# A change to a kernel

A Trainium2 kernel in raw Bass. Each change is traced through the code before it is run; then its result is given, and at the end why.

## The inputs

The reference program's inputs, by name, type and shape:

~~~text
L0_attn_hidden_states: float32 [2, 512, 256]
L0_attn_in_proj_w: float32 [256, 1344]
L0_attn_conv_w: float32 [768, 4]
L0_attn_conv_b: float32 [768]
L0_attn_A_log: float32 [64]
L0_attn_D: float32 [64]
L0_attn_dt_bias: float32 [64]
L0_attn_norm_w: float32 [512]
L0_attn_out_proj_w: float32 [512, 256]
L0_ffn_A: float32 [8, 64, 256]
L0_ffn_Bw: float32 [8, 256, 64]
L0_ffn_Wg: float32 [8, 256]
L1_attn_w_q: float32 [256, 2048]
L1_attn_b_q: float32 [2048]
L1_attn_w_down: float32 [256, 64]
L1_attn_b_down: float32 [64]
L1_attn_w_up: float32 [64, 1024]
L1_attn_b_up: float32 [1024]
L1_attn_w_o: float32 [2048, 256]
L1_attn_b_o: float32 [256]
L1_attn_qn_w: float32 [128]
L1_attn_kn_w: float32 [128]
L1_attn_gate_w: float32 [16, 128, 128]
L1_attn_gate_b: float32 [16, 128]
L1_ffn_router_w: float32 [32, 256]
L1_ffn_e_bias: float32 [32]
L1_ffn_W_gate: float32 [32, 256, 128]
L1_ffn_W_up: float32 [32, 256, 128]
L1_ffn_W_down: float32 [32, 128, 256]
L1_ffn_shared_gate: float32 [256, 256]
L1_ffn_shared_up: float32 [256, 256]
L1_ffn_shared_down: float32 [256, 256]
~~~

## The kernel

This version passes the check below. Parts that the changes do not touch are left out, as marked.

~~~python
from contextlib import ExitStack
import numpy as np
import concourse.bass as bass
from concourse import mybir
F32 = mybir.dt.float32
U32 = mybir.dt.uint32
ALU = mybir.AluOpType
ACT = mybir.ActivationFunctionType
AX = mybir.AxisListType
P = 128
BATCH, SEQ, DM = 2, 512, 256
NT = BATCH * SEQ
TILES = NT // P
HALVES = NT // 512
KD = DM // P
TPH = TILES // HALVES
INTER, HEADS, PDIM, NSTATE, KCONV = 512, 64, 8, 128, 4
# ... lines 18 to 20 left out
Q = 32
# ... lines 22 to 26 left out
AH, HD, NKV, LATENT = 16, 128, 4, 64
KVG = AH // NKV
QKH = AH + NKV
SEL_TOPK, SEL_DIM = 64, 64
SOFTCAP = 30.0
SLOPE = [2.0 ** (-8.0 * (h + 1) / AH) for h in range(AH)]
KEY_COL = [0, 512, 1024, 896]
NCOL = 1280
VW = HD + 1
LATER, TAKEN, FAR = -1e30, -3e38, -1e30
NE, NG, TKG, TOPK, MSCALE = 32, 8, 3, 4, 2.5
CAP = -(-5 * NT // (4 * NE))
SLOTS = NE * CAP
ST = SLOTS // P
EG = 8
EI = 128
LN_EPS = 1e-5
SEMAPHORES = 256
class Signal:
    def __init__(self, ctx, nc, name):
        self.sem = ctx.enter_context(nc.semaphore(name))
        self.n = 0
    def by(self, ins):
        ins.then_inc(self.sem, 1)
        self.n += 1
    def then_wait(self, eng, ins):
        self.by(ins)
        eng.wait_ge(self.sem, self.n)
def spread(ap, axis, n):
    a = ap.unsqueeze(axis)
    shape = list(a.shape)
    shape[axis] = n
# ... lines 59 to 64 stand in the diff
    return dram.rearrange("(k p) n -> p k n", p=P)
def transpose_rows(pe, nc, m, bank, ready, done):
    for h in range(HALVES):
        for k in range(KD):
            for j in range(TPH):
# ... lines 70 to 80 left out
def project_and_convolve(nc, m, a):
    with ExitStack() as ctx:
        sig = lambda name: Signal(ctx, nc, "proj_" + name)
        sb = lambda name, shape: ctx.enter_context(nc.sbuf_tensor("proj_" + name, shape, F32))
# ... lines 85 to 109 left out
        with nc.Block() as block:
            @block.sync
            def _(sp):
                sp.dma_start(m.ident[:, :], a["c_ident"]).then_inc(x_in.sem, 16)
                for h in range(HALVES):
                    sp.dma_start(m.x[:, TPH * h:TPH * (h + 1), :],
                                 rows(a["x"])[:, TPH * h:TPH * (h + 1), :]).then_inc(x_in.sem, 16)
# ... lines 117 to 131 left out
            def _(pool):
# ... lines 133 to 140 left out
                pool.dma_start(m.d_row[:, :], a["L0_attn_D"].partition_broadcast(P)).then_inc(m.const_in.sem, 16)
# ... lines 142 to 174 left out
            def _(sc):
# ... lines 176 to 198 left out
                for n, ct in enumerate(order):
# ... lines 200 to 202 left out
                    nc.scalar.activation(lin[:, n % 2, :], acc[:, n % 2, :], ACT.Identity, scale=0.5,
                                         bias=hb[:, ct:ct + 1])
                    lin_th.by(nc.scalar.activation(th[:, n % 2, :], acc[:, n % 2, :], ACT.Tanh, scale=0.5,
                                                   bias=hb[:, ct:ct + 1]))
# ... lines 207 to 255 left out
def within_chunks(nc, m, a):
    with ExitStack() as ctx:
        sig = lambda name: Signal(ctx, nc, "chunk_" + name)
        sb = lambda name, shape: ctx.enter_context(nc.sbuf_tensor("chunk_" + name, shape, F32))
# ... lines 260 to 272 left out
        with nc.Block() as block:
# ... lines 274 to 319 left out
            def _(sc):
# ... lines 321 to 327 left out
                def intra_out(i):
                    sc.wait_ge(intra_ps.sem, i + 1)
                    src = m.ps[0:Q, 4:8, :].rearrange("t b (h g d) -> t b h g d", g=G, d=PDIM)
                    for g in range(G):
                        dst = m.xc[Q * g:Q * (g + 1), 0:4, P * i:P * (i + 1)]
# ... lines 333 to 383 left out
def carry_states(nc, m, a):
    with ExitStack() as ctx:
        sig = lambda name: Signal(ctx, nc, "state_" + name)
        sb = lambda name, shape: ctx.enter_context(nc.sbuf_tensor("state_" + name, shape, F32))
# ... lines 388 to 393 left out
        sq = sb("sq", [P, INTER])
        ss = sb("ss", [P, TILES])
# ... lines 396 to 407 left out
        dve, pl, wn, mv_ready, rs_ready, resid = (sig(n) for n in ("dve3", "pool3", "wn", "mv_ready", "rs_ready",
                                                                  "resid"))
        tiles = [i // 2 + TPH * (i % 2) for i in range(TILES)]
        with nc.Block() as block:
# ... lines 412 to 467 left out
            def _(sc):
                for n, i in enumerate(tiles):
                    sc.wait_ge(z_ps.sem, n + 1)
                    if n >= 2:
                        sc.wait_ge(gt_ps.sem, n - 1)
                    th_ready.by(nc.scalar.activation(th[:, n % 2, :], m.ps[:, 5, :], ACT.Tanh, scale=0.125))
                    sc.wait_ge(y2.sem, n + 1)
                    ss_ready.by(nc.scalar.activation(sq[:, :], y[:, n % 2, :, :].rearrange("p h d -> p (h d)"),
                                                     ACT.Square, accum_out=ss[:, n:n + 1]))
                    sc.wait_ge(gt_ps.sem, n + 1)
                    gt_sb.by(nc.scalar.copy(gt[:, n % 2, :], m.ps[:, 6, :]))
            @block.vector
            def _(v):
# ... lines 481 to 494 left out
                def normalise(n):
                    i = tiles[n]
                    v.wait_ge(rs_ready.sem, n + 1)
                    v.wait_ge(mv_ready.sem, n + 1)
                    resid.by(nc.vector.tensor_scalar(m.x[:, i, :], r[:, n % 2, :], mv[:, n % 2, 0:1],
                                                     rs[:, n % 2, 0:1], ALU.subtract, ALU.mult))
# ... lines 501 to 586 left out
def lora_experts(nc, m, a):
    with ExitStack() as ctx:
        sig = lambda name: Signal(ctx, nc, "lora_" + name)
        sb = lambda name, shape: ctx.enter_context(nc.sbuf_tensor("lora_" + name, shape, F32))
# ... lines 591 to 603 left out
        hT_ps, hT_sb, y_ps, dve, pl = (sig(n) for n in ("hT_ps", "hT_sb", "y_ps", "dve4", "pool4"))
        mv_ready, rs_ready, x_ready = sig("mv_ready"), sig("rs_ready"), sig("x_ready")
        NJ = LE * LR // P
        with nc.Block() as block:
# ... lines 608 to 676 left out
            def _(v):
# ... lines 678 to 680 left out
                dve.then_wait(v, nc.vector.tensor_reduce(mx[:, :], lps, AX.X, ALU.max))
                ex_in.then_wait(v, nc.vector.tensor_tensor(lg[:, :, :], lps, spread(mx[:, :], 2, LE), ALU.subtract))
                dve.then_wait(v, nc.vector.tensor_scalar(hot[:, :, :], lg[:, :, :], 0.0, None, ALU.is_equal))
                dve.then_wait(v, nc.vector.tensor_tensor(hot[:, :, :], hot[:, :, :], spread(m.first8[:, :], 1, TILES),
                                                         ALU.mult))
                dve.then_wait(v, nc.vector.tensor_reduce(mx[:, :], hot[:, :, :], AX.X, ALU.max))
                dve.then_wait(v, nc.vector.tensor_tensor(hot[:, :, :], hot[:, :, :], spread(mx[:, :], 2, LE),
                                                         ALU.is_equal))
                v.wait_ge(ex_out.sem, 1)
                dve.then_wait(v, nc.vector.tensor_reduce(sm[:, :], ex[:, :, :], AX.X, ALU.add))
# ... lines 691 to 693 left out
                def tail(i):
# ... lines 695 to 697 left out
                    dve.then_wait(v, nc.vector.tensor_tensor(work.r[:, i % 2, :], m.ps[:, 3 + 4 * (i % 2), 0:DM],
# ... lines 699 to 715 left out
            def _(pool):
                for i in range(TILES):
                    ln_scale(nc, pool, m, work, i, pl, mv_ready, rs_ready)
def load_qkv(nc, m, a, sp):
    sp.dma_start(m.w_down[:, :, :], k_tiles(a["L1_attn_w_down"])).then_inc(m.qkv_in.sem, 16)
    sp.dma_start(m.b_down[:, :], a["L1_attn_b_down"].unsqueeze(1), allow_slow_non_contiguous=True
                 ).then_inc(m.qkv_in.sem, 16)
    sp.dma_start(m.w_up[:, :], a["L1_attn_w_up"]).then_inc(m.qkv_in.sem, 16)
    sp.dma_start(m.b_up[:, :], a["L1_attn_b_up"].partition_broadcast(P)).then_inc(m.qkv_in.sem, 16)
# ... lines 725 to 735 stand in the diff
        latT = sb("latT", [LATENT, NT])
        cw = sb("cw", [P, 2, TPH, HD])
# ... lines 738 to 753 stand in the diff
                load_qkv(nc, m, a, sp)
            @block.tensor
            def _(pe):
                pe.wait_ge(m.qkv_in.sem, 16 * QKV_LOADS)
                transpose_rows(pe, nc, m, 0, lambda i: None, xt_ps)
                pe.wait_ge(xt_sb.sem, 4)
                for h in range(HALVES):
                    for k in range(KD):
                        last = nc.tensor.matmul(m.ps[0:LATENT, 4 + h, :], m.w_down[:, k, :],
# ... lines 763 to 837 stand in the diff
                    v_ready.by(nc.vector.tensor_tensor(m.v[:, i, :, 0:HD],
# ... lines 839 to 969 stand in the diff
        yT_ps, yT_sb, g_ps, g_sb, z_ready, gb_ready, dve = (sig(n) for n in (
            "yT_ps", "yT_sb", "g_ps", "g_sb", "z_ready", "gb_ready", "dve7"))
        todo = [(b, h) for b in range(BATCH) for h in range(AH)]
# ... lines 973 to 978 stand in the diff
                def scores(n):
                    b, h = todo[n]
# ... lines 981 to 1000 left out
                def turn(n):
                    pe.wait_ge(y_sb.sem, n + 1)
                    if n >= 1:
                        pe.wait_ge(yT_sb.sem, n)
                    for j in range(TPH):
                        last = nc.tensor.transpose(m.ps[:, 5, P * j:P * (j + 1)], yn[:, n % 2, j, :], m.ident[:, :])
                    yT_ps.by(last)
# ... lines 1008 to 1025 left out
            def _(sc):
                def cap(n):
                    sc.wait_ge(s_ps.sem, n + 1)
# ... lines 1029 to 1032 left out
                def gating(n):
# ... lines 1034 to 1038 left out
                    g_sb.by(nc.scalar.activation(tg[:, n % 2, :], m.ps[:, 6, :], ACT.Tanh,
                                                 bias=gb[:, todo[n][1]:todo[n][1] + 1]))
                sc.wait_ge(gb_ready.sem, 1)
                cap(0)
                for n in range(N):
                    sc.wait_ge(biased.sem, n + 1)
# ... lines 1045 to 1052 left out
            def normalise(v, n):
                v.wait_ge(y_ps.sem, n + 1)
                if n >= 2:
                    v.wait_ge(yT_ps.sem, n - 1)
                y3 = m.ps[:, 3, 0:3 * VW].rearrange("p (j d) -> p j d", d=VW)
                nc.vector.reciprocal(rd[:, n % 2, 0:3], y3[:, :, HD])
                dve.then_wait(v, nc.vector.reciprocal(rd[:, n % 2, 3:4], m.ps[:, 4, HD:HD + 1]))
                nc.vector.scalar_tensor_tensor(yn[:, n % 2, 0:3, :], y3[:, :, 0:HD], 0.5,
                                               spread(rd[:, n % 2, 0:3], 2, HD), ALU.mult, ALU.mult)
                y_sb.by(nc.vector.tensor_scalar(yn[:, n % 2, 3, :], m.ps[:, 4, 0:HD], rd[:, n % 2, 3:4], 0.5,
                                                ALU.mult, ALU.mult))
            @block.vector
            def _(v):
                v.wait_ge(m.attn_in.sem, 16 * ATTN_LOADS)
                gb_ready.by(nc.vector.tensor_scalar(gb[:, :], m.gate_b[:, :], 0.5, None, ALU.mult))
                def finish(n):
                    b, h = todo[n]
                    v.wait_ge(g_sb.sem, n + 1)
                    z_ready.by(nc.vector.scalar_tensor_tensor(m.qT[:, h, SEQ * b:SEQ * (b + 1)], tg[:, n % 2, :], 1.0,
                                                              yT[:, n % 2, :], ALU.add, ALU.mult))
# ... lines 1073 to 1079 stand in the diff
                    if n >= 1:
                        normalise(v, n - 1)
                normalise(v, N - 1)
                finish(N - 2)
                finish(N - 1)
def attention_output(nc, m, a):
    with ExitStack() as ctx:
        sig = lambda name: Signal(ctx, nc, "out_" + name)
        sb = lambda name, shape: ctx.enter_context(nc.sbuf_tensor("out_" + name, shape, F32))
        work = ln_work(sb)
# ... lines 1090 to 1097 stand in the diff
                    for h in range(AH):
                        last = nc.tensor.matmul(m.ps[:, i % 2, 0:DM], m.qT[:, h, P * i:P * (i + 1)], m.w_o[:, h, :],
                                                start=h == 0, stop=h == AH - 1)
# ... lines 1101 to 1107 stand in the diff
                    v.wait_ge(xb.sem, i + 1)
                    if i >= 2:
                        v.wait_ge(x_ready.sem, i - 1)
                    dve.then_wait(v, nc.vector.tensor_tensor(work.r[:, i % 2, :], m.ps[:, i % 2, 0:DM], m.x[:, i, :],
                                                             ALU.add))
                    ln_stats(nc, v, work, i, dve, mv_ready)
                    ln_apply(nc, v, m, work, i, i, rs_ready, x_ready)
            @block.gpsimd
            def _(pool):
                for i in range(TILES):
                    ln_scale(nc, pool, m, work, i, pl, mv_ready, rs_ready)
def load_up_down(nc, m, a, sp):
    for h in range(2):
        e = slice(16 * h, 16 * h + 16)
        for k in range(KD):
            sp.dma_start(m.w_up_e[:, e, k, :], a["L1_ffn_W_up"][e, P * k:P * (k + 1), :].rearrange("e p i -> p e i")
                         ).then_inc(m.up_in.sem, 16)
    for h in range(2):
        e = slice(16 * h, 16 * h + 16)
        sp.dma_start(m.w_down_e[:, e, :], a["L1_ffn_W_down"][e, :, :].rearrange("e i d -> i e d")
                     ).then_inc(m.down_in.sem, 16)
def load_gate(nc, m, a, sp):
    for k in range(KD):
        sp.dma_start(m.w_gate_e[:, :, k, :], a["L1_ffn_W_gate"][:, P * k:P * (k + 1), :].rearrange("e p i -> p e i")
                     ).then_inc(m.gate_in.sem, 16)
# ... lines 1133 to 1139 stand in the diff
        before = sb("before", [P, P])
        every = sb("every", [P, P])
        lower = sb("lower", [P, NG, NG])
# ... lines 1143 to 1149 left out
        top = sb("top", [P, TILES, 8])
# ... lines 1151 to 1159 left out
        sw = sb("sw", [P, ST, NE])
# ... lines 1161 to 1166 left out
        with nc.Block() as block:
            @block.sync
            def _(sp):
                sp.dma_start(rw[:, :], a["L1_ffn_router_w"]).then_inc(c_in.sem, 16)
                sp.dma_start(eb[:, :], a["L1_ffn_e_bias"].partition_broadcast(P)).then_inc(c_in.sem, 16)
                sp.dma_start(before[:, :], a["c_before"]).then_inc(c_in.sem, 16)
                sp.dma_start(lower[:, :, :], a["c_lower"]).then_inc(c_in.sem, 16)
# ... lines 1174 to 1181 stand in the diff
                transpose_rows(pe, nc, m, 0, lambda i: None, xt_ps)
                for k in range(KD):
                    last = nc.tensor.transpose(m.ps[:, 4, NE * k:NE * (k + 1)], rw[:, P * k:P * (k + 1)],
                                               m.ident[0:NE, 0:NE])
# ... lines 1186 to 1215 left out
                pe.wait_ge(m.gate_in.sem, 16 * KD)
                pe.wait_ge(m.up_in.sem, 16 * 2 * KD)
                def down(g):
                    pe.wait_ge(h_ready.sem, g + 1)
                    if g == 0:
                        pe.wait_ge(m.down_in.sem, 32)
# ... lines 1222 to 1266 left out
            def _(pool):
                nc.gpsimd.memset(restart[:, :, 1:], 1.0)
                nc.gpsimd.memset(restart[:, :, 0:1], 0.0)
                ready.by(nc.gpsimd.memset(every[:, :], 1.0))
            @block.vector
            def _(v):
# ... lines 1273 to 1319 left out
                info_ready.then_wait(v, stt(info[:, :, 1:], mk[:, :, :], MSCALE, spread(cnt[:, :], 2, NE), ALU.mult,
# ... lines 1321 to 1339 left out
                    v.wait_ge(gu_ps.sem, 2 * g + 2)
                    h_ready.by(tt(hT[:, EG * CAP * g:EG * CAP * (g + 1)], sg[:, g % 2, :],
                                  m.ps[:, 2 * (g % 2) + 1, 0:EG * CAP], ALU.mult))
# ... lines 1343 to 1349 stand in the diff
        back = sb("back", [P, ST, NT])
        y = sb("y", [P, ST, DM])
        sg = sb("sg", [P, 2, 512])
        hs = sb("hs", [P, KD, NT])
# ... lines 1354 to 1357 left out
        mv_ready, rs_ready, x_ready, dve, pl = (sig(n) for n in ("mv_ready", "rs_ready", "x_ready", "dve10", "pool10"))
        with nc.Block() as block:
            @block.sync
            def _(sp):
                for n, name in enumerate(("gate", "up", "down")):
                    sp.dma_start(w_row[:, n, :, :], k_tiles(a["L1_ffn_shared_" + name])).then_inc(c_in.sem, 16)
                sp.dma_start(token[:, :], a["c_iota"]).then_inc(c_in.sem, 16)
                for i in range(TILES):
                    sp.wait_ge(x_ready.sem, i + 1)
                    sp.dma_start(rows(out)[:, i, :], m.x[:, i, :]).then_inc(m.stored.sem, 16)
                sp.wait_ge(m.stored.sem, 16 * TILES)
            @block.tensor
            def _(pe):
# ... lines 1371 to 1386 left out
                pe.wait_ge(y_sb.sem, ST // 2)
# ... lines 1388 to 1396 left out
                pe.wait_ge(back_ready.sem, ST)
                for i in range(TILES):
# ... lines 1399 to 1402 left out
                    dst = m.ps[:, 4 + i % 2, 0:DM]
# ... lines 1404 to 1423 left out
            def _(v):
# ... lines 1425 to 1435 left out
                for i in range(TILES):
# ... lines 1437 to 1439 left out
                    dve.then_wait(v, nc.vector.tensor_tensor(work.r[:, i % 2, :], m.ps[:, 4 + i % 2, 0:DM],
# ... lines 1441 to 1444 left out
            def _(pool):
                for i in range(TILES):
                    ln_scale(nc, pool, m, work, i, pl, mv_ready, rs_ready)
def constants():
# ... lines 1449 to 1472 left out
    dist = np.zeros((P, NCOL))
# ... lines 1474 to 1479 left out
def build(nc, a, out, upto=99):
    ctx = ExitStack()
    with ctx:
        m = Memory()
        sb = lambda name, shape, dt=F32: ctx.enter_context(nc.sbuf_tensor(name, shape, dt))
        m.ps = ctx.enter_context(nc.psum_tensor("ps", [P, 8, 512], F32))
        m.x = sb("x", [P, TILES, DM])
        m.xT = sb("xT", [P, KD, NT])
        m.ident = sb("ident", [P, P])
# ... lines 1489 to 1496 stand in the diff
            m.b_down = sba("b_down", [LATENT, 1])
            m.b_o = sba("b_o", [P, DM])
            m.gate_b = sba("gate_b", [P, AH])
            m.w_q = sba("w_q", [P, KD, AH * HD])
            first_layer(nc, m, a, upto)
# ... lines 1502 to 1509 stand in the diff
                m.b_up = sbo("b_up", [P, 2 * NKV * HD])
                m.b_q = sbo("b_q", [P, AH * HD])
# ... lines 1512 to 1538 stand in the diff
            m.lw_a = sbl("lw_a", [P, LE * LR // P, DM])
            m.lw_b = sbl("lw_b", [P, KD, LE, LR])
            m.lw_g = sbl("lw_g", [LE, DM])
# ... lines 1542 to 1573 left out
def store(nc, m, out):
    with ExitStack() as ctx:
        stored = Signal(ctx, nc, "stored")
        with nc.Block() as block:
            @block.sync
            def _(sp):
                sp.dma_start(rows(out), m.x[:, :, :]).then_inc(stored.sem, 16)
                sp.wait_ge(stored.sem, 16)
# ... lines 1582 to 1595 left out
~~~

## The check

Each version is built for the chip and then run in the instruction-level simulator with its race detector on. The run must end, and the outputs must be finite and agree with the reference within bounds. A version can fail by a data race, a semaphore race, a deadlock, NaN or inf, wrong values, a read of memory that it has not written, or a refusal by the build. The simulator fills memory that was never written with NaN and refuses most reads of bytes that still belong to an earlier tile.

## Change 1, to the kernel above

~~~diff
--- before.py
+++ after.py
@@ -59,6 +59,19 @@
     return a.broadcast_to(shape)
 class Memory:
     pass
+class Space:
+    def __init__(self, ap):
+        self.ap, self.at = ap, 0
+    def take(self, parts, *shape):
+        n = int(np.prod(shape))
+        assert self.at + n <= self.ap.shape[1], (self.at, n)
+        piece = self.ap[0:parts, self.at:self.at + n]
+        self.at += n
+        names = "abcd"[:len(shape)]
+        if len(shape) > 1:
+            piece = piece.rearrange(f"p ({' '.join(names)}) -> p {' '.join(names)}",
+                                    **{k: v for k, v in zip(names[1:], shape[1:])})
+        return piece
 def rows(dram):
     return dram.rearrange("(i p) d -> p i d", p=P)
 def k_tiles(dram):
@@ -725,11 +738,12 @@
     sp.dma_start(m.b_q[:, :], a["L1_attn_b_q"].partition_broadcast(P)).then_inc(m.qkv_in.sem, 16)
     for k, name in enumerate(("L1_attn_qn_w", "L1_attn_kn_w")):
         sp.dma_start(m.norm_qk[:, k, :], a[name].partition_broadcast(P)).then_inc(m.qkv_in.sem, 16)
+    sp.dma_start(m.dist, a["c_dist"]).then_inc(m.qkv_in.sem, 16)
     sp.dma_start(m.cos_row[:, :, :], a["c_cos"]).then_inc(m.qkv_in.sem, 16)
     sp.dma_start(m.sin_row[:, :, :], a["c_sin"]).then_inc(m.qkv_in.sem, 16)
     sp.dma_start(m.w_q[:, :, :], k_tiles(a["L1_attn_w_q"])).then_inc(m.qkv_in.sem, 16)
-QKV_LOADS = 10
-def make_qkv(nc, m, a):
+QKV_LOADS = 11
+def prepare_attention(nc, m, a):
     with ExitStack() as ctx:
         sig = lambda name: Signal(ctx, nc, "qkv_" + name)
         sb = lambda name, shape: ctx.enter_context(nc.sbuf_tensor("qkv_" + name, shape, F32))
@@ -738,16 +752,21 @@
         sw = sb("sw", [P, 2, TPH, HD])
         qb = sb("qb", [P, 2, QKH, HD])
         t1 = sb("t1", [P, QKH, HD])
-        t2 = sb("t2", [P, QKH, HD])
+        sq = m.cos_row
         ss = sb("ss5", [P, 2, QKH])
         half20 = sb("half20", [P, QKH])
+        s = sb("s", [P, 2, SEQ])
+        top = sb("top", [P, 8])
         xt_ps, xt_sb, lat_ps, lat_sb, tab = (sig(n) for n in ("xt_ps", "xt_sb", "lat_ps", "lat_sb", "tab"))
-        q_ps, kv_ps, qb_ready, v_ready, sq_ready = (sig(n) for n in ("q_ps", "kv_ps", "qb_ready", "v_ready",
-                                                                    "sq_ready"))
-        sum_ready, rs_ready, cos_ready, sin_ready = (sig(n) for n in ("sum_ready", "rs_ready", "cos_ready",
-                                                                     "sin_ready"))
-        rot, normed, turned, qk_sb, pl, ones = (sig(n) for n in ("rot", "normed", "turned", "qk_sb", "pool5", "ones"))
+        q_ps, kv_ps, qb_ready, v_ready, squared = (sig(n) for n in ("q_ps", "kv_ps", "qb_ready", "v_ready",
+                                                                   "squared"))
+        rs_ready, cos_ready, sin_ready, rot, normed = (sig(n) for n in ("rs_ready", "cos_ready", "sin_ready", "rot",
+                                                                       "normed"))
+        turned, qk_sb, pl, ones = (sig(n) for n in ("turned", "qk_sb", "pool5", "ones"))
+        s_ps, s_sb, causal, dropped, kept, s_turned, biased, dve = (sig(n) for n in (
+            "s_ps", "s_sb", "causal", "dropped", "kept", "s_turned", "biased", "dve6"))
         NG = QKH // 4
+        LAST = TILES + 3
         with nc.Block() as block:
             @block.sync
             def _(sp):
@@ -763,75 +782,107 @@
                                                 m.xT[:, k, 512 * h:512 * (h + 1)], start=k == 0, stop=k == KD - 1)
                     lat_ps.by(last)
                 pe.wait_ge(lat_sb.sem, 2)
-                def turn(i):
-                    pe.wait_ge(normed.sem, i + 1)
-                    for g in range(NG):
-                        n = NG * i + g
-                        if n >= 2:
-                            pe.wait_ge(qk_sb.sem, n - 1)
-                        for j in range(4):
-                            last = nc.tensor.transpose(m.ps[:, 6 + n % 2, P * j:P * (j + 1)],
-                                                       qb[:, i % 2, 4 * g + j, :], m.ident[:, :])
-                        turned.by(last)
-                for i in range(TILES):
+                def project(i):
+                    t = slice(P * i, P * (i + 1))
                     if i >= 1:
                         pe.wait_ge(qb_ready.sem, 2 * i)
                         pe.wait_ge(v_ready.sem, i)
-                    t = slice(P * i, P * (i + 1))
+                    for c in range(2):
+                        last = nc.tensor.matmul(m.ps[:, 4 + c, :], latT[:, t], m.w_up[:, 512 * c:512 * (c + 1)],
+                                                start=True, stop=True)
+                    kv_ps.by(last)
                     for c in range(4):
                         for k in range(KD):
                             last = nc.tensor.matmul(m.ps[:, c, :], m.xT[:, k, t], m.w_q[:, k, 512 * c:512 * (c + 1)],
                                                     start=k == 0, stop=k == KD - 1)
-                    q_ps.by(last)
-                    for c in range(2):
-                        last = nc.tensor.matmul(m.ps[:, 4 + c, :], latT[:, t], m.w_up[:, 512 * c:512 * (c + 1)],
-                                                start=True, stop=True)
-                    kv_ps.by(last)
+                        if c == 3:
+                            q_ps.by(last)
+                        if i >= 1:
+                            turn(i - 1, c)
                     if i >= 1:
-                        turn(i - 1)
-                turn(TILES - 1)
+                        turn(i - 1, 4)
+                def turn(i, g):
+                    if g == 0:
+                        pe.wait_ge(normed.sem, i + 1)
+                    n = NG * i + g
+                    if n >= 1:
+                        pe.wait_ge(qk_sb.sem, n)
+                    for j in range(4):
+                        last = nc.tensor.transpose(m.ps[:, 6, P * j:P * (j + 1)], qb[:, i % 2, 4 * g + j, :],
+                                                   m.ident[:, :])
+                    turned.by(last)
+                def select_scores(i):
+                    b, j = i // TPH, i % TPH
+                    pe.wait_ge(qk_sb.sem, NG * (i + 1))
+                    if i >= 2:
+                        pe.wait_ge(biased.sem, i - 1)
+                    s_ps.by(nc.tensor.matmul(m.ps[:, 7, 0:P * (j + 1)], m.qT[0:SEL_DIM, 0, P * i:P * (i + 1)],
+                                             m.kT[0:SEL_DIM, 0, SEQ * b:SEQ * b + P * (j + 1)], start=True, stop=True))
+                def select_turn(i):
+                    pe.wait_ge(kept.sem, i + 1)
+                    if i + 1 < TILES:
+                        pe.wait_ge(s_sb.sem, i + 2)
+                    else:
+                        pe.wait_ge(biased.sem, i)
+                    for k in range(i % TPH + 1):
+                        last = nc.tensor.transpose(m.ps[:, 7, P * k:P * (k + 1)], s[:, i % 2, P * k:P * (k + 1)],
+                                                   m.ident[:, :])
+                    s_turned.by(last)
+                for i in range(LAST):
+                    if 2 <= i < TILES + 2:
+                        select_scores(i - 2)
+                    if i < TILES:
+                        project(i)
+                    elif i == TILES:
+                        for g in range(NG):
+                            turn(TILES - 1, g)
+                    if i >= 3:
+                        select_turn(i - 3)
             @block.scalar
             def _(sc):
                 for h in range(HALVES):
                     sc.wait_ge(lat_ps.sem, h + 1)
                     lat_sb.by(nc.scalar.activation(latT[:, 512 * h:512 * (h + 1)], m.ps[0:LATENT, 4 + h, :],
                                                    ACT.Identity, bias=m.b_down[:, 0:1]))
-                def copy_turned(i):
-                    for g in range(NG):
-                        n = NG * i + g
-                        sc.wait_ge(turned.sem, n + 1)
-                        dst = (m.qT[:, 4 * g:4 * g + 4, P * i:P * (i + 1)] if g < 4
-                               else m.kT[:, :, P * i:P * (i + 1)])
-                        qk_sb.by(nc.scalar.copy(dst, m.ps[:, 6 + n % 2, :].rearrange("p (j t) -> p j t", t=P)))
-                for i in range(TILES):
-                    sc.wait_ge(qb_ready.sem, 2 * i + 2)
-                    if i >= 1:
-                        sc.wait_ge(rot.sem, i)
-                    sq_ready.by(nc.scalar.activation(t1[:, :, :], qb[:, i % 2, :, :], ACT.Square))
-                    if i >= 1:
-                        copy_turned(i - 1)
-                copy_turned(TILES - 1)
+                def copy_turned(i, g):
+                    sc.wait_ge(turned.sem, NG * i + g + 1)
+                    dst = (m.qT[:, 4 * g:4 * g + 4, P * i:P * (i + 1)] if g < 4 else m.kT[:, :, P * i:P * (i + 1)])
+                    qk_sb.by(nc.scalar.copy(dst, m.ps[:, 6, :].rearrange("p (j t) -> p j t", t=P)))
+                for i in range(LAST):
+                    if 2 <= i < TILES + 2:
+                        w = P * ((i - 2) % TPH + 1)
+                        sc.wait_ge(s_ps.sem, i - 1)
+                        if i >= 4:
+                            sc.wait_ge(s_turned.sem, i - 3)
+                        s_sb.by(nc.scalar.copy(s[:, i % 2, 0:w], m.ps[:, 7, 0:w]))
+                    if 1 <= i <= TILES:
+                        for g in range(NG):
+                            copy_turned(i - 1, g)
+                    if i < TILES:
+                        sc.wait_ge(qb_ready.sem, 2 * i + 2)
+                        if i >= 2:
+                            sc.wait_ge(normed.sem, i - 1)
+                        for h in range(QKH):
+                            if squared.n >= TPH:
+                                sc.wait_ge(squared.sem, squared.n - TPH + 1)
+                            squared.by(nc.scalar.activation(sq[:, squared.n % TPH, :], qb[:, i % 2, h, :], ACT.Square,
+                                                            accum_out=ss[:, i % 2, h:h + 1]))
             @block.vector
             def _(v):
                 v.wait_ge(m.qkv_in.sem, 16 * QKV_LOADS)
                 copy_transposed(v, nc.vector.tensor_copy, m, 0, xt_ps, xt_sb)
-                for s in range(2):
-                    nc.vector.tensor_tensor(cw[:, s, :, :], m.cos_row[:, :, :], spread(m.norm_qk[:, s, :], 1, TPH),
+                for n in range(2):
+                    nc.vector.tensor_tensor(cw[:, n, :, :], m.cos_row[:, :, :], spread(m.norm_qk[:, n, :], 1, TPH),
                                             ALU.mult)
                     for o in range(2):
-                        last = nc.vector.tensor_tensor(sw[:, s, :, o::2], m.sin_row[:, :, o::2],
-                                                       spread(m.norm_qk[:, s, 1 - o::2], 1, TPH), ALU.mult)
+                        last = nc.vector.tensor_tensor(sw[:, n, :, o::2], m.sin_row[:, :, o::2],
+                                                       spread(m.norm_qk[:, n, 1 - o::2], 1, TPH), ALU.mult)
                     tab.by(last)
                 v.wait_ge(tab.sem, 2)
-                for i in range(TILES):
-                    j = i % TPH
+                def add_bias(i):
                     b = qb[:, i % 2, :, :]
                     if i >= 2:
                         v.wait_ge(turned.sem, NG * (i - 1))
-                    v.wait_ge(q_ps.sem, i + 1)
-                    qb_ready.by(nc.vector.tensor_tensor(b[:, 0:16, :].rearrange("p h d -> p (h d)"),
-                                                        m.ps[:, 0:4, :].rearrange("p b n -> p (b n)"), m.b_q[:, :],
-                                                        ALU.add))
                     v.wait_ge(kv_ps.sem, i + 1)
                     qb_ready.by(nc.vector.tensor_tensor(b[:, 16:20, :].rearrange("p h d -> p (h d)"), m.ps[:, 4, :],
                                                         m.b_up[:, 0:512], ALU.add))
@@ -839,131 +890,101 @@
                                                        m.ps[:, 5, :].rearrange("p (g d) -> p g d", d=HD),
                                                        m.b_up[:, 512:1024].rearrange("p (g d) -> p g d", d=HD),
                                                        ALU.add))
-                    v.wait_ge(sq_ready.sem, i + 1)
-                    sum_ready.then_wait(v, nc.vector.tensor_reduce(ss[:, i % 2, :], t1[:, :, :], AX.X, ALU.add))
-                    for s, h0, h1 in ((0, 0, 16), (1, 16, 20)):
+                    v.wait_ge(q_ps.sem, i + 1)
+                    qb_ready.by(nc.vector.tensor_tensor(b[:, 0:16, :].rearrange("p h d -> p (h d)"),
+                                                        m.ps[:, 0:4, :].rearrange("p b n -> p (b n)"), m.b_q[:, :],
+                                                        ALU.add))
+                def sin_part(i):
+                    b, j = qb[:, i % 2, :, :], i % TPH
+                    v.wait_ge(qb_ready.sem, 2 * i + 2)
+                    if i >= 1:
+                        v.wait_ge(rot.sem, i)
+                    for n, h0, h1 in ((0, 0, 16), (1, 16, 20)):
                         for o in range(2):
                             last = nc.vector.tensor_tensor(t1[:, h0:h1, o::2], b[:, h0:h1, 1 - o::2],
-                                                           spread(sw[:, s, j, o::2], 1, h1 - h0), ALU.mult)
-                    sin_ready.then_wait(v, last)
-                    v.wait_ge(cos_ready.sem, i + 1)
-                    rot.then_wait(v, nc.vector.tensor_tensor(t2[:, :, :], t2[:, :, :], t1[:, :, :], ALU.add))
+                                                           spread(sw[:, n, j, o::2], 1, h1 - h0), ALU.mult)
+                    sin_ready.by(last)
+                def normalise(i):
+                    v.wait_ge(rot.sem, i + 1)
                     v.wait_ge(rs_ready.sem, i + 1)
-                    normed.by(nc.vector.tensor_tensor(b, t2[:, :, :], spread(ss[:, i % 2, :], 2, HD), ALU.mult))
-            @block.gpsimd
-            def _(pool):
-                ones.by(nc.gpsimd.memset(m.v[:, :, :, HD:HD + 1], 1.0))
-                ones.then_wait(pool, nc.gpsimd.memset(half20[:, :], -0.5))
-                pool.wait_ge(tab.sem, 2)
-                for i in range(TILES):
-                    j = i % TPH
-                    pool.wait_ge(qb_ready.sem, 2 * i + 2)
-                    if i >= 1:
-                        pool.wait_ge(normed.sem, i)
-                    for s, h0, h1 in ((0, 0, 16), (1, 16, 20)):
-                        last = nc.gpsimd.tensor_tensor(t2[:, h0:h1, :], qb[:, i % 2, h0:h1, :],
-                                                       spread(cw[:, s, j, :], 1, h1 - h0), ALU.mult)
-                    cos_ready.by(last)
-                    pool.wait_ge(sum_ready.sem, i + 1)
-                    pl.then_wait(pool, nc.gpsimd.tensor_scalar(ss[:, i % 2, :], ss[:, i % 2, :], 1.0 / HD, 1e-6,
-                                                               ALU.mult, ALU.add))
-                    rs_ready.by(nc.gpsimd.tensor_tensor(ss[:, i % 2, :], ss[:, i % 2, :], half20[:, :], ALU.pow))
-def select_keys(nc, m, a):
-    with ExitStack() as ctx:
-        sig = lambda name: Signal(ctx, nc, "sel_" + name)
-        sb = lambda name, shape: ctx.enter_context(nc.sbuf_tensor("sel_" + name, shape, F32))
-        s = sb("s", [P, 2, SEQ])
-        top = sb("top", [P, 8])
-        s_ps, s_sb, causal, dropped, kept, turned, biased, dve = (sig(n) for n in (
-            "s_ps", "s_sb", "causal", "dropped", "kept", "turned6", "biased", "dve6"))
-        with nc.Block() as block:
-            @block.sync
-            def _(sp):
-                load_attention(nc, m, a, sp)
-            @block.tensor
-            def _(pe):
-                def turn(i):
-                    j = i % TPH
-                    pe.wait_ge(kept.sem, i + 1)
-                    if i >= 1:
-                        pe.wait_ge(biased.sem, i)
-                    for k in range(j + 1):
-                        last = nc.tensor.transpose(m.ps[:, 2, P * k:P * (k + 1)], s[:, i % 2, P * k:P * (k + 1)],
-                                                   m.ident[:, :])
-                    turned.by(last)
-                for i in range(TILES):
-                    b, j = i // TPH, i % TPH
-                    if i >= 2:
-                        pe.wait_ge(s_sb.sem, i - 1)
-                    s_ps.by(nc.tensor.matmul(m.ps[:, i % 2, 0:P * (j + 1)], m.qT[0:SEL_DIM, 0, P * i:P * (i + 1)],
-                                             m.kT[0:SEL_DIM, 0, SEQ * b:SEQ * b + P * (j + 1)], start=True, stop=True))
-                    if i >= 1:
-                        turn(i - 1)
-                turn(TILES - 1)
-            @block.scalar
-            def _(sc):
-                for i in range(TILES):
-                    w = P * (i % TPH + 1)
-                    sc.wait_ge(s_ps.sem, i + 1)
-                    if i >= 2:
-                        sc.wait_ge(turned.sem, i - 1)
-                    s_sb.by(nc.scalar.copy(s[:, i % 2, 0:w], m.ps[:, i % 2, 0:w]))
-            def keep_self(pool, i):
-                j = i % TPH
-                diagonal = s[:, i % 2, P * j:P * (j + 1)]
-                pool.wait_ge(dropped.sem, i + 1)
-                kept.by(nc.gpsimd.affine_select(diagonal, diagonal, [[-1, P]], ALU.not_equal, 0.0, base=0,
-                                                channel_multiplier=1))
-            @block.gpsimd
-            def _(pool):
-                for i in range(TILES):
-                    j = i % TPH
-                    diagonal = s[:, i % 2, P * j:P * (j + 1)]
-                    pool.wait_ge(s_sb.sem, i + 1)
-                    causal.by(nc.gpsimd.affine_select(diagonal, diagonal, [[-1, P]], ALU.is_ge, LATER, base=0,
-                                                      channel_multiplier=1))
-                    if i >= 1:
-                        keep_self(pool, i - 1)
-                keep_self(pool, TILES - 1)
-            @block.vector
-            def _(v):
-                v.wait_ge(m.attn_in.sem, 16 * ATTN_LOADS)
-                def bias(i):
-                    b, j = i // TPH, i % TPH
-                    v.wait_ge(turned.sem, i + 1)
-                    for k in range(j + 1):
-                        c = KEY_COL[k] + P * (j - k)
-                        last = nc.vector.scalar_tensor_tensor(m.bias[:, b, c:c + P], m.ps[:, 2, P * k:P * (k + 1)],
-                                                              FAR, m.dist[:, c:c + P], ALU.mult, ALU.add)
-                    biased.by(last)
-                for i in range(TILES):
+                    normed.by(nc.vector.tensor_tensor(qb[:, i % 2, :, :], qb[:, i % 2, :, :],
+                                                      spread(ss[:, i % 2, :], 2, HD), ALU.mult))
+                def keep_best(i):
                     w = P * (i % TPH + 1)
                     v.wait_ge(causal.sem, i + 1)
                     for _ in range(SEL_TOPK // 8):
                         dve.then_wait(v, nc.vector.max(top[:, :], s[:, i % 2, 0:w]))
                         dve.then_wait(v, nc.vector.match_replace(s[:, i % 2, 0:w], top[:, :], s[:, i % 2, 0:w], TAKEN))
                     dropped.by(nc.vector.tensor_scalar(s[:, i % 2, 0:w], s[:, i % 2, 0:w], TAKEN / 2, None, ALU.is_gt))
-                    if i >= 1:
-                        bias(i - 1)
-                bias(TILES - 1)
+                def bias(i):
+                    b, j = i // TPH, i % TPH
+                    v.wait_ge(s_turned.sem, i + 1)
+                    for k in range(j + 1):
+                        c = KEY_COL[k] + P * (j - k)
+                        last = nc.vector.scalar_tensor_tensor(m.bias[b][:, c:c + P], m.ps[:, 7, P * k:P * (k + 1)],
+                                                              FAR, m.dist[:, c:c + P], ALU.mult, ALU.add)
+                    biased.by(last)
+                for i in range(LAST):
+                    if i < TILES:
+                        add_bias(i)
+                        sin_part(i)
+                    if 2 <= i < TILES + 2:
+                        keep_best(i - 2)
+                    if i < TILES:
+                        normalise(i)
+                    if i >= 3:
+                        bias(i - 3)
+            @block.gpsimd
+            def _(pool):
+                ones.by(nc.gpsimd.memset(m.v[:, :, :, HD:HD + 1], 1.0))
+                ones.then_wait(pool, nc.gpsimd.memset(half20[:, :], -0.5))
+                pool.wait_ge(tab.sem, 2)
+                def diagonal(i):
+                    j = i % TPH
+                    return s[:, i % 2, P * j:P * (j + 1)]
+                for i in range(LAST):
+                    if 2 <= i < TILES + 2:
+                        pool.wait_ge(s_sb.sem, i - 1)
+                        causal.by(nc.gpsimd.affine_select(diagonal(i - 2), diagonal(i - 2), [[-1, P]], ALU.is_ge,
+                                                          LATER, base=0, channel_multiplier=1))
+                    if i < TILES:
+                        j = i % TPH
+                        b = qb[:, i % 2, :, :]
+                        pool.wait_ge(sin_ready.sem, i + 1)
+                        pool.wait_ge(squared.sem, QKH * (i + 1))
+                        for n, h0, h1 in ((0, 0, 16), (1, 16, 20)):
+                            last = nc.gpsimd.tensor_tensor(b[:, h0:h1, :], b[:, h0:h1, :],
+                                                           spread(cw[:, n, j, :], 1, h1 - h0), ALU.mult)
+                        cos_ready.then_wait(pool, last)
+                        rot.by(nc.gpsimd.tensor_tensor(b, b, t1[:, :, :], ALU.add))
+                        pl.then_wait(pool, nc.gpsimd.tensor_scalar(ss[:, i % 2, :], ss[:, i % 2, :], 1.0 / HD, 1e-6,
+                                                                   ALU.mult, ALU.add))
+                        rs_ready.by(nc.gpsimd.tensor_tensor(ss[:, i % 2, :], ss[:, i % 2, :], half20[:, :], ALU.pow))
+                    if 2 <= i < TILES + 2:
+                        pool.wait_ge(dropped.sem, i - 1)
+                        kept.by(nc.gpsimd.affine_select(diagonal(i - 2), diagonal(i - 2), [[-1, P]], ALU.not_equal,
+                                                        0.0, base=0, channel_multiplier=1))
 def load_attention(nc, m, a, sp):
-    sp.dma_start(m.dist[:, :], a["c_dist"]).then_inc(m.attn_in.sem, 16)
     sp.dma_start(m.gate_b[:, :], a["L1_attn_gate_b"].rearrange("h e -> e h"), allow_slow_non_contiguous=True
                  ).then_inc(m.attn_in.sem, 16)
-    sp.dma_start(m.gate_w[:, :, :], a["L1_attn_gate_w"].rearrange("h d e -> d h e")).then_inc(m.attn_in.sem, 16)
-    sp.dma_start(m.w_o[:, :, :], a["L1_attn_w_o"].rearrange("(h d) n -> d h n", d=P)).then_inc(m.attn_in.sem, 16)
-    sp.dma_start(m.b_o[:, :], a["L1_attn_b_o"].partition_broadcast(P)).then_inc(m.attn_in.sem, 16)
-ATTN_LOADS = 5
+    for h in range(2):
+        sp.dma_start(m.gate_w[:, 8 * h:8 * h + 8, :],
+                     a["L1_attn_gate_w"][8 * h:8 * h + 8, :, :].rearrange("h d e -> d h e")).then_inc(m.attn_in.sem, 16)
+    sp.dma_start(m.w_o[:, :, :], a["L1_attn_w_o"].rearrange("(h d) n -> d h n", d=P)).then_inc(m.wo_in.sem, 16)
+    sp.dma_start(m.b_o[:, :], a["L1_attn_b_o"].partition_broadcast(P)).then_inc(m.wo_in.sem, 16)
+ATTN_LOADS = 3
 def attend(nc, m, a):
     with ExitStack() as ctx:
         sig = lambda name: Signal(ctx, nc, "att_" + name)
         sb = lambda name, shape: ctx.enter_context(nc.sbuf_tensor("att_" + name, shape, F32))
-        t = sb("t", [P, 2, NCOL])
-        p = sb("p", [P, 2, NCOL])
         rd = sb("rd", [P, 2, TPH])
-        yn = sb("yn", [P, 2, TPH, HD])
-        yT = sb("yT", [P, 2, SEQ])
-        tg = sb("tg", [P, 2, SEQ])
+        c = 0
+        parts = []
+        for n in (NCOL, NCOL, SEQ, SEQ, SEQ):
+            parts.append(m.rows[:, c:c + 2 * n].rearrange("p (u n) -> p u n", u=2))
+            c += 2 * n
+        t, p, yn, yT, tg = parts
+        yn = yn.rearrange("p u (j d) -> p u j d", d=HD)
         gb = sb("gb", [P, AH])
         s_ps, capped, biased, p_ready, y_ps, y_sb = (sig(n) for n in ("s_ps", "capped", "biased", "p_ready", "y_ps",
                                                                      "y_sb"))
@@ -973,6 +994,10 @@
         N = len(todo)
         flat = m.ps[:, 0:3, :].rearrange("p b n -> p (b n)")
         with nc.Block() as block:
+            @block.sync
+            def _(sp):
+                load_attention(nc, m, a, sp)
+                load_gate(nc, m, a, sp)
             @block.tensor
             def _(pe):
                 pe.wait_ge(m.attn_in.sem, 16 * ATTN_LOADS)
@@ -1073,7 +1098,7 @@
                 for n in range(N):
                     b, h = todo[n]
                     v.wait_ge(capped.sem, n + 1)
-                    biased.by(nc.vector.scalar_tensor_tensor(t[:, n % 2, :], m.bias[:, b, :], SLOPE[h] / SOFTCAP,
+                    biased.by(nc.vector.scalar_tensor_tensor(t[:, n % 2, :], m.bias[b], SLOPE[h] / SOFTCAP,
                                                              t[:, n % 2, :], ALU.mult, ALU.add))
                     if n >= 2:
                         finish(n - 2)
@@ -1090,8 +1115,12 @@
         o_ps, mv_ready, rs_ready, x_ready, xb, dve, pl = (sig(n) for n in ("o_ps", "mv_ready", "rs_ready", "x_ready",
                                                                           "xb", "dve8", "pool8"))
         with nc.Block() as block:
+            @block.sync
+            def _(sp):
+                load_up_down(nc, m, a, sp)
             @block.tensor
             def _(pe):
+                pe.wait_ge(m.wo_in.sem, 32)
                 for i in range(TILES):
                     if i >= 2:
                         pe.wait_ge(mv_ready.sem, i - 1)
@@ -1101,7 +1130,7 @@
                     o_ps.by(last)
             @block.vector
             def _(v):
-                v.wait_ge(m.attn_in.sem, 16 * ATTN_LOADS)
+                v.wait_ge(m.wo_in.sem, 32)
                 for i in range(TILES):
                     xb.by(nc.vector.tensor_tensor(m.x[:, i, :], m.x[:, i, :], m.b_o[:, :], ALU.add))
                     v.wait_ge(o_ps.sem, i + 1)
@@ -1133,7 +1162,8 @@
 def route_and_run_experts(nc, m, a):
     with ExitStack() as ctx:
         sig = lambda name: Signal(ctx, nc, "moe_" + name)
-        sb = lambda name, shape: ctx.enter_context(nc.sbuf_tensor("moe_" + name, shape, F32))
+        space = Space(m.free)
+        sb = lambda name, shape: space.take(*shape)
         rw = sb("rw", [NE, DM])
         rT = sb("rT", [P, KD, NE])
         eb = sb("eb", [P, NE])
@@ -1174,8 +1204,6 @@
                 sp.dma_start(iota[:, :], a["c_iota"][:, 0:CAP]).then_inc(c_in.sem, 16)
                 sp.dma_start(own[:, :, :], a["c_own"]).then_inc(c_in.sem, 16)
                 sp.dma_start(info[:, :, 0:1], a["c_token"], allow_slow_non_contiguous=True).then_inc(c_in.sem, 16)
-                load_gate(nc, m, a, sp)
-                load_up_down(nc, m, a, sp)
             @block.tensor
             def _(pe):
                 pe.wait_ge(c_in.sem, 16 * 7)
@@ -1343,7 +1371,8 @@
 def combine_and_store(nc, m, a, out):
     with ExitStack() as ctx:
         sig = lambda name: Signal(ctx, nc, "end_" + name)
-        sb = lambda name, shape: ctx.enter_context(nc.sbuf_tensor("end_" + name, shape, F32))
+        spaces = [Space(m.free), Space(m.weights), Space(m.kv)]
+        sb = lambda name, shape: next(s for s in spaces if s.at + int(np.prod(shape[1:])) <= s.ap.shape[1]).take(*shape)
         w_row = sb("w_row", [P, 3, KD, DM])
         wT = sb("wT", [P, 3, KD, DM])
         token = sb("token", [P, NT])
@@ -1489,8 +1518,8 @@
         m.half = sb("half", [P, 1])
         m.wz_in, m.late_in, m.const_in = (Signal(ctx, nc, n) for n in ("wz_in", "late_in", "const_in"))
         m.lora_in, m.qkv_in, m.attn_in = (Signal(ctx, nc, n) for n in ("lora_in", "qkv_in", "attn_in"))
-        m.gate_in, m.up_in, m.down_in, m.stored, m.slots_ready = (Signal(ctx, nc, n) for n in (
-            "gate_in", "up_in", "down_in", "stored", "slots_ready"))
+        m.wo_in, m.gate_in, m.up_in, m.down_in, m.stored, m.slots_ready = (Signal(ctx, nc, n) for n in (
+            "wo_in", "gate_in", "up_in", "down_in", "stored", "slots_ready"))
         with ExitStack() as attention:
             sba = lambda name, shape: attention.enter_context(nc.sbuf_tensor(name, shape, F32))
             m.w_down = sba("w_down", [P, KD, LATENT])
@@ -1502,8 +1531,12 @@
             if upto < 5:
                 return store(nc, m, out)
             m.qT = sba("qT", [P, AH, NT])
-            m.kT = sba("kT", [P, NKV, NT])
-            m.v = sba("v", [P, TILES, NKV, VW])
+            m.kv = sba("kv", [P, NKV * NT + TILES * NKV * VW])
+            m.kT = m.kv[:, 0:NKV * NT].rearrange("p (g t) -> p g t", t=NT)
+            m.v = m.kv[:, NKV * NT:].rearrange("p (i g d) -> p i g d", g=NKV, d=VW)
+            bias = sba("bias", [P, BATCH, NCOL])
+            m.bias = [bias[:, b, :] for b in range(BATCH)]
+            m.dist = m.bias[1]
             with ExitStack() as once:
                 sbo = lambda name, shape: once.enter_context(nc.sbuf_tensor(name, shape, F32))
                 m.w_up = sbo("w_up", [LATENT, 2 * NKV * HD])
@@ -1512,27 +1545,24 @@
                 m.norm_qk = sbo("norm_qk", [P, 2, HD])
                 m.cos_row = sbo("cos_row", [P, TPH, HD])
                 m.sin_row = sbo("sin_row", [P, TPH, HD])
-                make_qkv(nc, m, a)
-            m.gate_w = sba("gate_w", [P, AH, HD])
+                prepare_attention(nc, m, a)
             m.w_o = m.w_q[:, :, :].rearrange("p k (h n) -> p (k h) n", n=DM)
-            m.bias = sba("bias", [P, BATCH, NCOL])
-            m.dist = sba("dist", [P, NCOL])
-            select_keys(nc, m, a)
+            m.gate_w = m.xT[:, :, :].rearrange("p k (h e) -> p (k h) e", e=HD)
+            m.weights = sba("weights", [P, 2 * NE * DM])
+            m.rows = m.weights[:, 0:NE * DM]
+            m.w_gate_e = m.weights[:, NE * DM:].rearrange("p (e k i) -> p e k i", k=KD, i=EI)
+            m.w_up_e = m.kv[:, 0:NE * KD * EI].rearrange("p (e k i) -> p e k i", k=KD, i=EI)
+            m.w_down_e = m.rows.rearrange("p (e d) -> p e d", d=DM)
             attend(nc, m, a)
             attention_output(nc, m, a)
-        if upto < 9:
-            return store(nc, m, out)
-        nc.all_engine_barrier(sems_to_clear=range(m.slots_ready.sem.num + 1, SEMAPHORES))
-        m.yT = sb("yT", [P, KD, SLOTS])
-        m.w_gate_e = sb("w_gate_e", [P, NE, KD, EI])
-        m.slot_token = sb("slot_token", [P, ST])
-        m.slot_weight = sb("slot_weight", [P, ST])
-        with ExitStack() as experts:
-            sbe = lambda name, shape: experts.enter_context(nc.sbuf_tensor(name, shape, F32))
-            m.w_up_e = sbe("w_up_e", [P, NE, KD, EI])
-            m.w_down_e = sbe("w_down_e", [P, NE, DM])
+            nc.all_engine_barrier(sems_to_clear=range(m.slots_ready.sem.num + 1, SEMAPHORES))
+            spare = m.qT[:, :, :].rearrange("p h t -> p (h t)")
+            m.yT = spare[:, 0:KD * SLOTS].rearrange("p (k s) -> p k s", k=KD)
+            m.free = spare[:, KD * SLOTS:]
+            m.slot_token = sba("slot_token", [P, ST])
+            m.slot_weight = sba("slot_weight", [P, ST])
             route_and_run_experts(nc, m, a)
-        combine_and_store(nc, m, a, out)
+            combine_and_store(nc, m, a, out)
 def first_layer(nc, m, a, upto):
         with ExitStack() as lora:
             sbl = lambda name, shape: lora.enter_context(nc.sbuf_tensor(name, shape, F32))
~~~

### Trace

1. Hunks in order.
 - `Space`: carves `[parts, n]` pieces from a flat AP.
 - `load_qkv`: adds the `m.dist` load; `QKV_LOADS` 10 to 11.
 - `make_qkv` and `select_keys` merge into `prepare_attention`: `sq = m.cos_row`, `t2` removed, `s` and `top` added, banks 0-3 q, 4-5 kv, 6 turned, 7 selection.
 - `load_attention` moves to `attend`; `ATTN_LOADS` 3; new `wo_in`.
 - `attend`: buffers cut from `m.rows`; gate load added. `attention_output`: up/down loads added, `wo_in` waits.
 - Route and combine: buffers from `Space`.
 - `build`: `kv`, `bias`, `dist = m.bias[1]`, `gate_w` over `xT`, `weights`, barrier inside the attention context, `yT`/`free` over `qT`.

2. Load counts. `load_qkv`: w_down, b_down, w_up, b_up, b_q, two norms, dist, cos, sin, w_q = 11. `load_attention`: gate_b plus two gate_w = 3; `wo_in` gets 32. Gate 2, up 2*2 = 4, down 2: these equal the waits `16 * KD`, `16 * 2 * KD` and 32. All are full-total waits.

3. Does bank 7 collide? Trip i=2: PE writes scores 0. ACT copies them, then runs `copy_turned(1, g)`. Trip 3: scores 1 has no `biased` wait, but it waits `qk_sb >= 10`. The tenth copy follows the scores 0 copy on ACT, whose queue the Trainium skill's PSUM page describes as strict FIFO. `select_turn(0)` then waits `s_sb >= 2`. Trip 6: scores 4 waits `biased >= 3`, so bias(2), reader of `select_turn(2)` from trip 5, is done. Trip 10: `select_turn(7)` has no newer scores and waits `biased >= 7`. Closed.

4. Bank 6: `turn` number n waits `qk_sb >= n`, so the previous copy is finished. Banks 4-5 in project(0) follow `lat_sb >= 2`; banks 0-3 follow `xt_sb >= 4`. Project(i) waits `qb_ready >= 2i` and `v_ready >= i`, covering all six banks.

5. In-place `qb`. DVE add_bias(i) waits `turned >= 5(i-1)`, so slot i-2 is free. `sin_part` waits its own `qb_ready >= 2i+2`. Pool waits `sin_ready >= i+1` and `squared >= 20(i+1)` before multiplying in place, so both other readers are done. `cos_ready.then_wait` precedes the add. Normalise waits `rot` and `rs_ready`. `t1` is rewritten only after `rot >= i`.

6. `ss`: ACT writes slot i%2 after `normed >= i-1`, which covers normalise(i-2). `sq`: square number n waits `squared >= n-3`, so writer n-4 of the slot is finished. Is `cos_row` still needed then? DVE's `v.wait_ge(tab.sem, 2)` precedes add_bias(0), which ACT awaits through `qb_ready`. Closed.

7. `s` slots: at trip i ACT waits `s_turned >= i-3`, which covers tile i-4, the slot's last reader. Pool `causal` follows `s_sb`, DVE follows `causal`, Pool `kept` follows `dropped`, and PE follows `kept`. Each DVE max and match step carries a completion wait.

8. Deadlock at trip 5. PE scores 3 needs `qk_sb` 20 (ACT trip 4) and `biased` 2 (bias(1), DVE trip 4). Project(5) needs `qb_ready` 10 from DVE trip 4. Its `turn(4, 0)` needs `normed` 5, also trip 4. `select_turn(2)` needs `kept` 3 (Pool trip 4) and `s_sb` 4 (ACT trip 5, first action, fed by scores 3). DVE bias(2) then follows. ACT's squares need add_bias(5), which needs `q_ps` 6. That increment comes after turns 0-2 of tile 4, whose copies ACT issues before its squares. No cycle; the tail trips 8-10 drain the same way.

9. `dist` aliases bias[1]. Does batch 1 destroy bytes still wanted? Column starts: k=0 gives 0,128,256,384; k=1 gives 512,640,768; k=2 gives 1024,1152; k=3 gives 896. All ten blocks are distinct and cover 1280. Batch 0 finishes with tile 3; batch 1 then reads and overwrites each block once.

10. Reused regions in later phases.
 - `gate_w` over `xT`: 16*128 = 2048 = 2*1024; `xT` is last read in the preceding Block. `w_o` over `w_q` likewise.
 - `attend` takes 2*(1280+1280+512*3) = 8192 = the `rows` width; gate weights use the other 8192.
 - `w_up_e` needs 8192 of kv's 4096+4128 = 8224, and loads only after `attend`.
 - `w_down_e` overwrites `rows` after `attend`. `attention_output` reads `qT`, not kv or rows.
 - CAP = 40, SLOTS = 1280, so `yT` takes 2560 and `free` has 13824, used after the all-engine barrier.
 The phase boundaries rest on Block ends joining the engines, as freed buffers between phases require.

11. Semaphores: `wo_in` is created before `slots_ready`, so it and the weight-load semaphores stay below the cleared range. The up/down DMAs may be in flight at the barrier, but their semaphores are not cleared and their memory stays allocated.

12. Space, prepare phase, in fp32 words.
 - x 2048, xT 2048, ident 128, half 1: 4225.
 - w_down 128, b_down 1, b_o 256, gate_b 16, w_q 4096: 8722.
 - qT 16384, kv 8224, bias 2560: 35890.
 - Once group: w_up 1024, b_up 1024, b_q 2048, norm 256, cos and sin 1024: 41266.
 - Local: latT 1024, cw 1024, sw 1024, qb 5120, t1 2560, ss 40, half20 20, s 1024, top 8 = 11844.
 The total is 53110 words, 212440 bytes. The Trainium skill's SBUF page leaves about 208 KiB. It fits by about 400 bytes, and small padding still fits.

13. Space, later phases. With weights: 35890+16384 = 52274 words; `attend` adds 24. `attention_output` adds `ln_work`, whose body is left out; about 930 words remain, and the visible `work.r` is indexed like 2*256 = 512. Route's complete list is left out, so its 13824 sum cannot be formed. Combine: w_row 1536, wT 1536, token 1024 go to `free`; back 10240 goes to `weights`; y 2560, sg 1024, hs 2048 go to `free`, leaving 4096. It holds nothing route must keep: `yT` lies outside `free`, and the slot arrays have their own tensors.

14. Forecast: no fault follows from the printed lines. The riskiest new access is bank 7 shared by scores and transposes without a first-trip `biased` wait; `pe.wait_ge(qk_sb.sem, NG * (i + 1))` closes it. The remaining doubt is the margin of about 400 bytes and the unseen `ln_work` and route sizes. The change is expected to pass.

Verdict before the run: it passes the check (chance of passing: 77 in 100).

### Result

The version passed the check.

## Why change 1 passed

A near version failed with a data race:

~~~text
PsumBankConflict: PSUM bank conflict (core 0): PE WRITE(ps) and the earlier DVE READ(ps) both use PSUM bank 7, partitions 0-31, and nothing orders them: the earlier instruction is DVE instruction #494 and engine PE is only synchronized with DVE instructions through #491.
[cut]
~~~

From that version to this one:

~~~diff
--- before.py
+++ after.py
@@ -823,4 +823,6 @@
                     if i + 1 < TILES:
                         pe.wait_ge(s_sb.sem, i + 2)
+                    else:
+                        pe.wait_ge(biased.sem, i)
                     for k in range(i % TPH + 1):
                         last = nc.tensor.transpose(m.ps[:, 7, P * k:P * (k + 1)], s[:, i % 2, P * k:P * (k + 1)],
~~~

The tightest place is PSUM bank 7, where scores and transposes now take turns. For tiles 0 to 6, `select_turn(i)` waits `s_sb >= i + 2`, so scores i+1 have been copied out. From tile 1 on, those scores had themselves waited `biased >= i`, so `bias(i-1)` had finished reading the previous transposes. Tile 7 has no later scores. `pe.wait_ge(biased.sem, i)` in the `else` branch asks for 7 and covers `bias(6)`.

The near version lacks exactly that branch. PE then has only `kept >= 8`, which reaches back through `dropped` to `keep_best(7)`. On DVE in trip 9, `bias(6)` comes after that and makes three reads of bank 7. The message fits: PE is synchronized through DVE #491, and the unordered read is #494, likely the third read of `bias(6)` against a transpose of `select_turn(7)`. The old `select_keys` transposed into bank 2 under `pe.wait_ge(biased.sem, i)` for every tile from 1.

The deciding rule is in the message and in the Trainium skill's PSUM page: two engines on one bank and quadrant must be ordered.

On a chip. No chip run of this version is shown, and a pass in the simulator leaves that open.

The trace in hindsight. The forecast was right. Step 3 decided it: it follows the last tile, "waits `biased >= 7`", which is the very line the near version lacks. Step 14 names the start of the same bank's sequence as riskiest, also properly closed. The recount gives 53110 words, 212440 bytes and about 400 bytes to spare. Step 10 rested on how Block ends join the engines, step 12 on padding being small, and step 13 on the left-out `ln_work` and route buffers. The pass settles that all of these fit and raise no reported race in the simulator.

To carry over. When scores and transposes are merged into one PSUM bank and a wait on the next tile's copy stands in for the reader's semaphore, run the last tile by hand, because it has no next tile to carry that order.
